# A change to a kernel

A Trainium2 kernel in Tile. Each change is traced through the code before it is run; then its result is given, and at the end why.

## The inputs

From the reference program:

~~~python
kernel_name = 'mk_conv_preact_d4_conv_nhwc96_e064d3'
~~~

The reference program's inputs, by name, type and shape:

~~~text
x: float32 [8, 64, 64, 96]
L0_conv_in_proj_w: float32 [384, 96]
L0_conv_conv_w: float32 [192, 1, 3, 3]
L0_conv_conv_b: float32 [192]
L0_conv_x_proj_w: float32 [4, 48, 192]
L0_conv_dt_proj_w: float32 [4, 192, 16]
L0_conv_dt_proj_b: float32 [4, 192]
L0_conv_A_logs: float32 [768, 16]
L0_conv_Ds: float32 [768]
L0_conv_ln_gamma: float32 [192]
L0_conv_ln_beta: float32 [192]
L0_conv_out_proj_w: float32 [96, 192]
L1_conv_in_proj_w: float32 [384, 96]
L1_conv_conv_w: float32 [192, 1, 3, 3]
L1_conv_conv_b: float32 [192]
L1_conv_x_proj_weight: float32 [4, 38, 192]
L1_conv_dt_projs_weight: float32 [4, 192, 6]
L1_conv_dt_projs_bias: float32 [4, 192]
L1_conv_A_logs: float32 [768, 16]
L1_conv_Ds: float32 [768]
L1_conv_out_norm_w: float32 [192]
L1_conv_out_norm_b: float32 [192]
L1_conv_out_proj_w: float32 [96, 192]
L2_conv_in_proj_w: float32 [384, 96]
L2_conv_conv_w: float32 [192, 1, 3, 3]
L2_conv_conv_b: float32 [192]
L2_conv_x_proj_w: float32 [4, 38, 192]
L2_conv_dt_projs_w: float32 [4, 192, 6]
L2_conv_dt_projs_b: float32 [4, 192]
L2_conv_A_logs: float32 [4, 192, 16]
L2_conv_Ds: float32 [4, 192]
L2_conv_ln_g: float32 [192]
L2_conv_ln_b: float32 [192]
L2_conv_out_proj_w: float32 [96, 192]
L3_conv_W_in: float32 [384, 96]
L3_conv_conv_w: float32 [192, 3]
L3_conv_conv_b: float32 [192]
L3_conv_W_x: float32 [38, 192]
L3_conv_W_dt: float32 [192, 6]
L3_conv_b_dt: float32 [192]
L3_conv_A_log: float32 [192, 16]
L3_conv_D: float32 [192]
L3_conv_W_out: float32 [96, 192]
~~~

## The kernel

This version passes the check below.

~~~python
from contextlib import ExitStack, contextmanager
from types import SimpleNamespace
import numpy as np
import concourse.bass as bass
import concourse.tile as tile
from concourse import mybir
from concourse._compat import with_exitstack
F32 = mybir.dt.float32
AF = mybir.ActivationFunctionType
ALU = mybir.AluOpType
PSUM = bass.MemoryType.PSUM
DRAM = bass.MemoryType.DRAM
NB, H, W, C = 8, 64, 64, 96
L = H * W
DI = 192
NS = 16
NT = 3
NJ = 8
NH = 4
CH = 512
NCH = L // CH
NB4 = 4
GROUP = 3
SEL, IDENT, GROUPS, MEAN = 0, 64, 192, 288
NEGMEAN, CEN_A, CEN_B, ONE, EPS, N_CONST = 416, 544, 672, 736, 737, 738
class Layer:
    def __init__(self, dirs, rank, order, taps, norm):
        self.dirs, self.rank, self.order, self.taps, self.norm = dirs, rank, order, taps, norm
        self.x_rows = 33 + rank if dirs == 1 else 64 + 33 + rank
        at = 0
        for name, n in (
            ("win_x", DI),
            ("win_z", DI),
            ("x_proj", min(dirs, 2) * 2 * self.x_rows),
            ("dt_w", dirs * (DI + NS)),
            ("a_log", dirs * NT * NJ),
            ("d", dirs * 2),
            ("conv_b", 2),
            ("gamma", 2),
            ("beta", 2),
            ("w_out", 2 * C),
        ):
            setattr(self, name, at)
            at += n
        self.width = at
LAYERS = [
    Layer(4, 16, "cross", 9, True),
    Layer(4, 6, "serpentine", 9, True),
    Layer(4, 6, "cross", 9, True),
    Layer(1, 6, "plain", 3, False),
]
W_MAX = max(y.width for y in LAYERS)
def pieces(order, across, c):
    o = 8 * c
    if order != "serpentine":
        if across:
            return [(lambda s: s, lambda y: y[:, :, o : o + 8].rearrange("p h w -> p w h"))]
        return [(lambda s: s, lambda y: y[:, o : o + 8, :])]
    up = slice(63 - o, 55 - o if o < 56 else None, -1)
    if not across:
        return [
            (lambda s: s[:, :, 0::2], lambda y: y[:, o : o + 8, 0::2]),
            (lambda s: s[:, :, 1::2], lambda y: y[:, up, 1::2]),
        ]
    right, left = slice(o, o + 8, 2), slice(o + 1, o + 8, 2)
    mirrored = slice(63 - o, 55 - o if o < 56 else None, -2)
    mirrored_odd = slice(62 - o, 55 - o if o < 56 else None, -2)
    even, odd = slice(0, 64, 2), slice(1, 64, 2)
    turned = "p h w -> p w h"
    return [
        (lambda s: s[:, 0::2, even], lambda y: y[:, even, right].rearrange(turned)),
        (lambda s: s[:, 1::2, even], lambda y: y[:, slice(63, None, -2), left].rearrange(turned)),
        (lambda s: s[:, 0::2, odd], lambda y: y[:, slice(62, None, -2), mirrored].rearrange(turned)),
        (lambda s: s[:, 1::2, odd], lambda y: y[:, odd, mirrored_odd].rearrange(turned)),
    ]
@contextmanager
def tables(tc, name):
    load = tc.keep_in_program_order(tc.nc.scalar.preload_act_table_set(name))
    with tc.issue_after(load.ins):
        yield
@with_exitstack
def kernel_body(ctx: ExitStack, tc: tile.TileContext, x_in, const_in, *rest):
    nc = tc.nc
    packs, convs, x_out = rest[:4], rest[4:8], rest[8]
    def pool(name, bufs, space=None):
        kind = {} if space is None else {"space": space}
        return ctx.enter_context(tc.tile_pool(name=name, bufs=bufs, **kind))
    env = SimpleNamespace(
        packs=packs,
        convs=convs,
        wts=pool("wts", 1),
        big=pool("big", 1),
        hpool=pool("h", 6),
        cpool=pool("c", 3),
        diags=pool("diag", 3),
        upool=pool("u", 4),
        deltas=pool("delta", 6),
        decays=pool("decay", 6),
        turned=pool("turned", 2),
        small=pool("small", 2),
        dram=pool("dram", 2, DRAM),
        ps_b=pool("ps_b", 2, PSUM),
        ps_y=pool("ps_y", 1, PSUM),
        ps_m=pool("ps_m", 2, PSUM),
    )
    env.const = pool("one", 1).tile([128, N_CONST], F32, name="const")
    nc.sync.dma_start(env.const, const_in)
    with tc.For_i(0, x_in.shape[0], 1) as b:
        of = x_in[bass.ds(b, 1)].rearrange("o c l -> (o c) l")
        x = load_x(tc, env, of)
        for n, ly in enumerate(LAYERS):
            if n == len(LAYERS) - 1:
                to = x_out[bass.ds(b, 1)].rearrange("o c l -> (o c) l")
            else:
                to = env.dram.tile([C, L], F32, tag="x", name=f"x_mem{n}")
            x = layer(tc, env, x, of, to, n, ly)
            of = to
def load_x(tc, env, of):
    x = [env.hpool.tile([128, L // 2], F32, tag="h", name="x")[0:C] for _ in range(2)]
    for r in range(2):
        tc.nc.sync.dma_start(x[r], of[:, r * L // 2 : (r + 1) * L // 2])
    return x
def layer(tc, env, x, x_of, x_to, n, ly):
    nc = tc.nc
    const, small, big = env.const, env.small, env.big
    sel = const[:, SEL : SEL + 64]
    ident = const[:, IDENT : IDENT + 128]
    mean_w = const[:, MEAN : MEAN + 128]
    R, K = ly.rank, ly.dirs
    XP = 33 + R
    def mm(name):
        return env.ps_m.tile([128, CH], F32, tag="mm", name=name)
    def wide(name):
        return env.ps_b.tile([128, 2 * CH], F32, tag="dbu", name=name)
    def chunk(c):
        return x[c // 4][:, c % 4 * CH : c % 4 * CH + CH]
    def piece(name):
        return env.deltas.tile([128, CH], F32, tag="delta", name=name)
    w = env.wts.tile([128, W_MAX], F32, tag="w", name=f"w{n}")[:, : ly.width]
    nc.sync.dma_start(w, env.packs[n])
    taps = env.cpool.tile([C, 9 * DI], F32, tag="c", name=f"taps{n}")
    taps = taps[:, : ly.taps * DI].rearrange("p (t d) -> p t d", d=DI)
    nc.sync.dma_start(
        taps.rearrange("p t d -> p (t d)"), env.convs[n].partition_broadcast(C)
    )
    win_x = w[0:C, ly.win_x : ly.win_x + DI]
    nc.vector.tensor_tensor(
        taps, taps, win_x.unsqueeze(1).to_broadcast([C, ly.taps, DI]), ALU.mult
    )
    d = env.wts.tile([128, 2], F32, tag="d", name=f"d{n}")
    for o, np_ in enumerate((128, 64)):
        at = ly.d + o * K
        nc.vector.tensor_reduce(
            d[0:np_, o : o + 1], w[0:np_, at : at + K], mybir.AxisListType.X, ALU.add
        )
    stats = small.tile([C, NCH, 6], F32, name="stats")
    for c in range(NCH):
        nc.vector.bn_stats(stats[:, c, :], chunk(c))
    mv = small.tile([C, 2], F32, name="mv")
    nc.vector.bn_aggr(mv, stats)
    groups = const[0:C, GROUPS : GROUPS + C]
    m_ps = mm("m_ps")
    nc.tensor.matmul(m_ps[0:C, 0:1], groups, mv[:, 0:1], start=True, stop=True)
    mean = small.tile([C, 1], F32, name="mean")
    nc.vector.tensor_copy(mean, m_ps[0:C, 0:1])
    off = small.tile([C, 1], F32, name="off")
    nc.vector.tensor_tensor(off, mv[:, 0:1], mean, ALU.subtract)
    var = small.tile([C, 1], F32, name="var")
    nc.vector.scalar_tensor_tensor(var, off, off, mv[:, 1:2], ALU.mult, ALU.add)
    v_ps = mm("v_ps")
    nc.tensor.matmul(v_ps[0:C, 0:1], groups, var, start=True, stop=True)
    scale = small.tile([C, 1], F32, name="scale")
    with tables(tc, "natural_log_exp_and_others"):
        nc.scalar.activation(scale, v_ps[0:C, 0:1], AF.Ln, bias=const[0:C, EPS : EPS + 1])
        nc.scalar.activation(scale, scale, AF.Exp, scale=-0.5)
    shift = small.tile([C, 1], F32, name="shift")
    nc.vector.scalar_tensor_tensor(shift, mean, -1.0, scale, ALU.mult, ALU.mult)
    image = ly.taps == 9
    xn = big.tile([C, (H + 2) * (W + 2)], F32, tag="big0", name="xn")
    if image:
        xn = xn.rearrange("p (h w) -> p h w", w=W + 2)
        nc.gpsimd.memset(xn[:, 0 :: H + 1, :], 0.0)
        nc.gpsimd.memset(xn[:, 1 : H + 1, 0 :: W + 1], 0.0)
    else:
        nc.gpsimd.memset(xn[:, 0:2], 0.0)
    for c in range(NCH):
        if image:
            to = xn[:, 1 + 8 * c : 9 + 8 * c, 1 : W + 1]
            of = chunk(c).rearrange("p (h w) -> p h w", w=W)
        else:
            to, of = xn[:, 2 + c * CH : 2 + (c + 1) * CH], chunk(c)
        nc.vector.tensor_scalar(to, of, scale, shift, ALU.mult, ALU.add)
    u_mem = [env.dram.tile([DI, L], F32, tag=f"u{o}", name=f"u{o}_{n}") for o in range(min(K, 2))]
    serpentine = ly.order == "serpentine"
    with tables(tc, "silu_and_others"):
        for half, (d0, nd) in enumerate(((0, 128), (128, 64))):
            u0 = [env.hpool.tile([128, L // 2], F32, tag="h", name="u0") for _ in range(2)]
            rows = [
                u0[c // 4][0:nd, c % 4 * CH : c % 4 * CH + CH].rearrange("p (h w) -> p h w", w=W)
                for c in range(NCH)
            ]
            for c0 in range(NCH if half == 0 else NCH // 2):
                both = (c0,) if half == 0 else (c0, c0 + NCH // 2)
                p = mm("conv")
                parts = [p[64 * o : 64 * o + nd] for o in range(len(both))]
                for t in range(ly.taps):
                    for c, part in zip(both, parts):
                        if image:
                            rhs = xn[:, 8 * c + t // 3 : 8 * c + t // 3 + 8, t % 3 : t % 3 + W]
                            out = part.rearrange("p (h w) -> p h w", w=W)
                        else:
                            rhs, out = xn[:, c * CH + t : (c + 1) * CH + t], part
                        nc.tensor.matmul(
                            out,
                            taps[:, t, d0 : d0 + nd],
                            rhs,
                            start=t == 0,
                            stop=t == ly.taps - 1,
                        )
                for o, (c, part) in enumerate(zip(both, parts)):
                    bias = w[64 * o : 64 * o + nd, ly.conv_b + half : ly.conv_b + half + 1]
                    got = part.rearrange("p (h w) -> p h w", w=W)
                    if serpentine:
                        even, odd = slice(0, W, 2), slice(1, W, 2)
                        nc.scalar.activation(
                            rows[c][:, :, even], got[:, :, even], AF.Silu, bias=bias
                        )
                        nc.scalar.activation(
                            rows[NCH - 1 - c][:, ::-1, odd], got[:, :, odd], AF.Silu, bias=bias
                        )
                    else:
                        nc.scalar.activation(rows[c], got, AF.Silu, bias=bias)
                        nc.sync.dma_start(
                            u_mem[0][d0 : d0 + nd, c * CH : (c + 1) * CH],
                            rows[c].rearrange("p h w -> p (h w)"),
                        )
            if serpentine:
                for r in range(2):
                    nc.sync.dma_start(
                        u_mem[0][d0 : d0 + nd, r * L // 2 : (r + 1) * L // 2], u0[r][0:nd]
                    )
            if K > 1:
                for v in range(2):
                    u1 = env.diags.tile([128, L // 2], F32, tag="diag", name="u1")
                    to = u1[0:nd].rearrange("p (w h) -> p w h", h=H)
                    for r in range(2):
                        of = u0[r][0:nd].rearrange("p (h w) -> p w h", w=W)
                        engine = nc.vector if r == 0 else nc.gpsimd
                        here = slice(32 * v, 32 * v + 32)
                        if serpentine:
                            there = slice(63 - 32 * v, 31 - 32 * v if v == 0 else None, -1)
                            up, down = slice(32 * r, 32 * r + 32, 2), slice(32 * r + 1, 32 * r + 32, 2)
                            engine.tensor_copy(to[:, :, up], of[:, here, 0::2])
                            engine.tensor_copy(to[:, :, down], of[:, there, 1::2])
                        else:
                            engine.tensor_copy(to[:, :, 32 * r : 32 * r + 32], of[:, here, :])
                    nc.sync.dma_start(
                        u_mem[1][d0 : d0 + nd, v * L // 2 : (v + 1) * L // 2], u1[0:nd]
                    )
    y_a = big.tile([128, L], F32, tag="big0", name="y_a")
    y_b = big.tile([128, L], F32, tag="big1", name="y_b")
    scans(tc, env, n, ly, w, u_mem, d, (y_a, y_b), mm, wide)
    x = load_x(tc, env, x_of)
    chunks = [slice(c * CH, (c + 1) * CH) for c in range(NCH)]
    halves = [slice(0, 64), slice(64, 128)]
    def single(o, name):
        return env.ps_y.tile([128, CH], F32, tag=f"y{o}", name=name)
    if ly.norm:
        with tables(tc, "natural_log_exp_and_others"):
            neg, cen_a = const[:, NEGMEAN : NEGMEAN + 128], const[:, CEN_A : CEN_A + 128]
            cen_b = const[:, CEN_B : CEN_B + 64]
            for c in range(0, NCH, 2):
                pair = chunks[c : c + 2]
                ca, cb = wide("ca").rearrange("p (o l) -> p o l", o=2), mm("cb")
                for o, s in enumerate(pair):
                    nc.tensor.matmul(ca[:, o], cen_a, y_a[:, s], start=True, stop=False)
                    nc.tensor.matmul(ca[:, o], neg, y_b[:, s], start=False, stop=True)
                for first, weights, y in ((True, neg[:, 0:64], y_a), (False, cen_b, y_b)):
                    for s, at in zip(pair, halves):
                        nc.tensor.matmul(cb[at], weights, y[:, s], start=first, stop=not first)
                sq_b = piece("sq_b")
                nc.scalar.activation(sq_b, cb, AF.Square)
                var = [single(o, "var") for o in range(2)]
                for o in range(2):
                    sq_a = piece("sq_a")
                    nc.scalar.activation(sq_a, ca[:, o], AF.Square)
                    nc.tensor.matmul(var[o], mean_w, sq_a, start=True, stop=False)
                for o, at in enumerate(halves):
                    nc.tensor.matmul(var[o], mean_w[at], sq_b[at], start=False, stop=True)
                for o, (s, at) in enumerate(zip(pair, halves)):
                    rstd = piece("rstd")
                    nc.scalar.activation(rstd, var[o], AF.Ln, bias=const[:, EPS : EPS + 1])
                    nc.scalar.activation(rstd, rstd, AF.Exp, scale=-0.5)
                    nc.vector.tensor_tensor(y_a[:, s], ca[:, o], rstd, ALU.mult)
                    nc.vector.tensor_tensor(y_b[at, pair[0]], cb[at], rstd[at], ALU.mult)
    with tables(tc, "silu_and_others"):
        for c in range(0, NCH, 2):
            pair = chunks[c : c + 2]
            z_a, z_b = wide("z_a").rearrange("p (o l) -> p o l", o=2), mm("z_b")
            xcs = []
            for o in range(2):
                xc = env.decays.tile([128, CH], F32, tag="d_a", name="xc")[0:C]
                nc.gpsimd.tensor_scalar(xc, chunk(c + o), scale, shift, ALU.mult, ALU.add)
                xcs.append(xc)
                at = ly.win_z
                nc.tensor.matmul(z_a[:, o], w[0:C, at : at + 128], xc, start=True, stop=True)
            for xc, at in zip(xcs, halves):
                z_w = w[0:C, ly.win_z + 128 : ly.win_z + DI]
                nc.tensor.matmul(z_b[at], z_w, xc, start=True, stop=True)
            of_b = y_b[:, pair[0]]
            if not ly.norm:
                of_b = mm("whole")
                for s, at in zip(pair, halves):
                    nc.tensor.matmul(of_b[at], sel, y_b[:, s], start=True, stop=True)
            gates = []
            for z, of, half in (
                (z_a[:, 0], y_a[:, pair[0]], 0),
                (z_a[:, 1], y_a[:, pair[1]], 0),
                (z_b, of_b, 1),
            ):
                gate = piece("gate")
                nc.scalar.activation(gate, z, AF.Silu)
                if ly.norm:
                    nc.vector.tensor_scalar(
                        of,
                        of,
                        w[:, ly.gamma + half : ly.gamma + half + 1],
                        w[:, ly.beta + half : ly.beta + half + 1],
                        ALU.mult,
                        ALU.add,
                    )
                nc.vector.tensor_tensor(gate, gate, of, ALU.mult)
                gates.append(gate)
            outs = [single(o, "out")[0:C] for o in range(2)]
            at = ly.w_out
            for o in range(2):
                nc.tensor.matmul(outs[o], w[:, at : at + C], gates[o], start=True, stop=False)
            for o, rows_ in enumerate(halves):
                nc.tensor.matmul(
                    outs[o], w[rows_, at + C : at + 2 * C], gates[2][rows_], start=False, stop=True
                )
            for o in range(2):
                nc.vector.tensor_tensor(chunk(c + o), chunk(c + o), outs[o], ALU.add)
            if c % 4 == 2:
                half = slice(c // 4 * L // 2, (c // 4 + 1) * L // 2)
                nc.sync.dma_start(x_to[:, half], x[c // 4])
    return x
def scans(tc, env, n, ly, w, u_mem, d, ys, mm, wide):
    nc = tc.nc
    const, small = env.const, env.small
    sel = const[:, SEL : SEL + 64]
    ident = const[:, IDENT : IDENT + 128]
    R, K = ly.rank, ly.dirs
    XP = 33 + R
    RS, SL = 6, 24
    def mem(tag, k, rows):
        return env.dram.tile([rows, L], F32, tag=tag, name=f"{tag}{k}_{n}", bufs=2)
    c_mem = {k: mem("cm", k, NS) for k in range(min(K, 2))}
    x_mem = {k: mem("xm", k, XP) for k in range(2, K)}
    c_mem.update(x_mem)
    walk = []
    for k in [0, 2, 1, 3][:K]:
        walk += [(k, c) for c in (range(NCH - 1, -1, -1) if k >= 2 else range(NCH))]
    n_s = len(walk) * RS
    us, dbls, cs, diags, turned, rests, deltas = {}, {}, {}, {}, {}, {}, {}
    inputs, decays, hs, states, sums = {}, {}, {}, {}, {}
    def place(s):
        i, r = divmod(s, RS)
        return i, r // NT, r % NT
    def load_u(i):
        if i >= len(walk):
            return
        k, c = walk[i]
        u = env.upool.tile([128, 2, CH], F32, tag="u", name="u")
        s = slice(c * CH, (c + 1) * CH)
        nc.sync.dma_start(u[:, 0, :], u_mem[k % 2][0:128, s])
        nc.sync.dma_start(u[0:64, 1, :], u_mem[k % 2][128:DI, s])
        us[i] = u
    def project(i, half):
        k = walk[i][0]
        if k >= 2:
            return
        u = us[i]
        if half == 0:
            dbls[i] = mm("x_dbl")[0 : ly.x_rows]
        at = ly.x_proj + (k * 2 + half) * ly.x_rows
        n_ = (128, 64)[half]
        nc.tensor.matmul(
            dbls[i], w[0:n_, at : at + ly.x_rows], u[0:n_, half, :], start=half == 0, stop=half == 1
        )
    def keep_x_dbl(i):
        k, c = walk[i]
        if k >= 2:
            return
        s = slice(c * CH, (c + 1) * CH)
        x_dbl = small.tile([128, CH], F32, tag="x_dbl", name="x_dbl")[0 : ly.x_rows]
        nc.scalar.activation(x_dbl, dbls[i], AF.Identity, bias=const[0 : ly.x_rows, ONE : ONE + 1])
        nc.sync.dma_start(c_mem[k][:, s], x_dbl[0:NS])
        if K > 1:
            nc.sync.dma_start(x_mem[k + 2][:, s], x_dbl[64 : 64 + XP])
        dbls[i] = x_dbl[0:XP]
    def load_x_dbl(i):
        if i >= len(walk):
            return
        k, c = walk[i]
        if k < 2:
            return
        x_dbl = small.tile([128, CH], F32, tag="x_dbl", name="x_dbl")[0:XP]
        nc.sync.dma_start(x_dbl, x_mem[k][:, c * CH : (c + 1) * CH])
        dbls[i] = x_dbl
    def spread_c(i, g):
        k, c = walk[i]
        t = env.cpool.tile([128, NH, CH], F32, tag="c", name="c")
        for half in range(2):
            n0 = half * NJ + g * NH
            of = c_mem[k][n0 : n0 + NH, c * CH : (c + 1) * CH]
            nc.sync.dma_start(t[64 * half : 64 * half + 64], of.partition_broadcast(64))
        cs[i, g] = t
    def block(b, ap):
        return ap[:, b::NB4]
    def turn_v(i, e, b):
        if e == 0 and b == 0:
            for name in ("delta_t", "du_t"):
                turned[i, name] = env.turned.tile([128, NB4, DI], F32, tag=name, name=name)
        if b == 0:
            v = mm("v")[:, 0 : 2 * (DI + NS)]
            turned[i, e, "v"] = v.rearrange("p (b d) -> p b d", b=2)
        at = ly.dt_w + walk[i][0] * (DI + NS)
        nc.tensor.matmul(
            turned[i, e, "v"][:, b],
            block(2 * e + b, dbls[i]),
            w[0:XP, at : at + DI + NS],
            start=True,
            stop=True,
        )
    def turn_u(i, e, b):
        if b == 0:
            turned[i, e, "u"] = mm("u_t")[:, 0 : 2 * DI].rearrange("p (b d) -> p b d", b=2)
        to, u = turned[i, e, "u"], us[i]
        nc.tensor.transpose(to[:, b, 0:128], block(2 * e + b, u[:, 0, :]), ident)
        nc.tensor.transpose(to[:, b, 128:DI], block(2 * e + b, u[0:64, 1, :]), ident[0:64, 0:64])
    def softplus(i, e, part):
        v = turned[i, e, "v"]
        if part == 0:
            rests[i, e] = env.turned.tile([128, 2, DI], F32, tag="rest", name="rest")
            nc.scalar.activation(rests[i, e], v[:, :, 0:DI], AF.Abs)
        elif part == 1:
            nc.scalar.activation(rests[i, e], rests[i, e], AF.Exp, scale=-1.0)
        else:
            nc.scalar.activation(rests[i, e], rests[i, e], AF.Ln, bias=1.0)
    def keep_b(i, e):
        bt = small.tile([128, 2, NS], F32, tag="bt", name="bt", bufs=4)
        nc.scalar.copy(bt, turned[i, e, "v"][:, :, DI:])
        turned[i, e, "b"] = bt
    def delta_of(i, e):
        nc.vector.scalar_tensor_tensor(
            turned[i, "delta_t"][:, 2 * e : 2 * e + 2],
            turned[i, e, "v"][:, :, 0:DI],
            0.0,
            rests.pop((i, e)),
            ALU.max,
            ALU.add,
        )
    def du_of(i, e):
        here = slice(2 * e, 2 * e + 2)
        nc.vector.tensor_tensor(
            turned[i, "du_t"][:, here], turned[i, "delta_t"][:, here], turned[i, e, "u"], ALU.mult
        )
    def diagonal(i, b):
        if b == 0:
            diags[i, 0] = env.diags.tile([128, NB4, NH, 64, 2], F32, tag="diag", name="diag")
        of = turned[i, b // 2, "b"][:, b % 2, 0:NJ].rearrange("p (q j) -> p q j", j=2)
        nc.gpsimd.tensor_tensor(
            diags[i, 0][:, b],
            sel.unsqueeze(1).unsqueeze(3).to_broadcast([128, NH, 64, 2]),
            of.unsqueeze(2).to_broadcast([128, NH, 64, 2]),
            ALU.mult,
        )
    def diagonals(i, first, n_):
        if first == 0:
            diags[i, 1] = env.diags.tile([128, NB4, NH, 64, 2], F32, tag="diag", name="diag")
        for q in range(first, first + n_):
            b, q = divmod(q, NJ)
            nc.scalar.activation(
                diags[i, 1][:, b, q // 2, :, q % 2],
                sel,
                AF.Copy,
                scale=turned[i, b // 2, "b"][:, b % 2, NJ + q : NJ + q + 1],
            )
    def turn_back(i, o, part):
        if part == 0:
            deltas[i, "ps", o] = mm("delta_ps")
        for b in (2 * part, 2 * part + 1):
            of = turned[i, "delta_t"][:, b]
            for half in range(o + 1):
                to = deltas[i, "ps", o][64 * half : 64 * half + 128 // (o + 1)]
                of_ = of[:, 0:128] if o == 0 else of[:, 128:DI]
                nc.tensor.matmul(block(b, to), of_, ident, start=True, stop=True)
    def keep_delta(i, t):
        delta = env.deltas.tile([128, CH], F32, tag="delta", name="delta")
        if t == 2:
            nc.scalar.copy(delta, deltas[i, "ps", 1])
        else:
            for half in range(2):
                of = deltas[i, "ps", 0][64 * t : 64 * t + 64]
                nc.scalar.copy(delta[64 * half : 64 * half + 64], of)
        deltas[i, t] = delta
    def enter(q):
        s, pair = divmod(q, 2)
        if not 0 <= s < n_s:
            return
        i, g, t = place(s)
        p = wide("dbu")
        to = p.rearrange("p (e l b j) -> p e b l j", e=2, b=NB4, j=2)
        du, diag = turned[i, "du_t"], diags[i, g]
        for b in range(NB4):
            for e in range(2):
                rows = slice(64 * e, 64 * e + 64)
                for half in range(2):
                    nc.tensor.matmul(
                        to[64 * half : 64 * half + 64, e, b],
                        du[rows, b, 64 * t : 64 * t + 64],
                        diag[rows, b, 2 * half + pair],
                        start=True,
                        stop=True,
                    )
        inputs[q] = p
    def decay(m):
        s, m4 = divmod(m, NH)
        if not 0 <= s < n_s:
            return
        i, g, t = place(s)
        d_a = env.decays.tile([128, CH], F32, tag="d_a", name="d_a")
        at = (walk[i][0] * NT + t) * NJ + g * NH + m4
        nc.scalar.activation(d_a, deltas[i, t], AF.Exp, scale=neg_a[:, at : at + 1])
        decays[m] = d_a
    def scan(m):
        s, m4 = divmod(m, NH)
        i, g, t = place(s)
        back, first = walk[i][0] >= 2, i % NCH == 0
        if m % (NCH * NT * NJ) == 0:
            states[i // NCH] = small.tile([128, NT * NJ], F32, tag="state", name="state")
        if m4 == 0:
            hs[s] = env.hpool.tile([128, NH, CH], F32, tag="h", name="h")
        flow = slice(None, None, -1) if back else slice(None)
        j = t * NJ + g * NH + m4
        p = inputs[m // 2].rearrange("p (l j) -> p l j", j=2)[:, :, m % 2]
        nc.vector.tensor_tensor_scan(
            hs[s][:, m4, flow],
            decays.pop(m)[:, flow],
            p[:, flow],
            0.0 if first else states[i // NCH][:, j : j + 1],
            ALU.mult,
            ALU.add,
        )
    def keep(s):
        i, g, t = place(s)
        at = t * NJ + g * NH
        last = 0 if walk[i][0] >= 2 else CH - 1
        nc.scalar.copy(states[i // NCH][:, at : at + NH], hs[s][:, :, last])
    def read_out(s):
        i, g, t = place(s)
        nc.gpsimd.tensor_tensor(hs[s], hs[s], cs[i, g], ALU.mult)
    def add_up(i, e):
        g, e = divmod(e, 6)
        if g == 0 and e == 0:
            sums[i] = [env.ps_y.tile([128, CH], F32, tag=f"y{o}", name=f"y{o}_ps") for o in range(2)]
        s = i * RS + g * NT
        if e < 4:
            work = [(0, 0, s, e), (0, 1, s + 1, e)]
        else:
            work = [(1, 0, s + 2, e - 4), (1, 1, s + 2, e - 2)]
        for o, half, of, state in work:
            nc.tensor.matmul(
                sums[i][o][64 * half : 64 * half + 64],
                sel,
                hs[of][:, state, :],
                start=g == 0 and e in (0, 4),
                stop=g == 1 and e in (3, 5),
                skip_group_check=True,
            )
    def close_sums(i, o):
        k, c = walk[i]
        p, y = sums[i][o].rearrange("p (o i) -> p o i", i=W), ys[o]
        y = y.rearrange("p (h w) -> p h w", w=W)
        u_ = us[i][:, o, :].rearrange("p (o i) -> p o i", i=W)
        for of, there in pieces(ly.order, k % 2 == 1, c):
            u, of, there = of(u_), of(p), there(y)
            if k % 2 == 1:
                of = of.rearrange("p w h -> p h w")
                there = there.rearrange("p w h -> p h w")
            if k == 0:
                np_ = (128, 64)[o]
                nc.vector.scalar_tensor_tensor(
                    there[0:np_], u[0:np_], d[0:np_, o : o + 1], of[0:np_], ALU.mult, ALU.add
                )
                if o == 1:
                    nc.scalar.copy(there[64:128], of[64:128])
            else:
                nc.vector.tensor_tensor(there, there, of, ALU.add)
    plan = {
        0: [(load_u, 2)],
        1: [(keep_x_dbl, 1)],
        2: [(turn_v, 1, 0, 0)],
        3: [(turn_v, 1, 0, 1)],
        4: [(keep_b, 1, 0), (softplus, 1, 0, 0)],
        5: [(softplus, 1, 0, 1)],
        6: [(softplus, 1, 0, 2), (diagonal, 1, 0), (turn_u, 1, 0, 0), (spread_c, 1, 0)],
        7: [(turn_u, 1, 0, 1)],
        8: [(delta_of, 1, 0)],
        9: [(turn_v, 1, 1, 0)],
        10: [(diagonal, 1, 1), (turn_v, 1, 1, 1), (close_sums, -1, 0)],
        11: [(keep_b, 1, 1), (softplus, 1, 1, 0)],
        12: [(softplus, 1, 1, 1), (du_of, 1, 0)],
        13: [(softplus, 1, 1, 2), (turn_u, 1, 1, 0), (diagonal, 1, 2)],
        14: [(turn_u, 1, 1, 1), (close_sums, -1, 1)],
        16: [(delta_of, 1, 1), (spread_c, 1, 1)],
        17: [(turn_back, 1, 0, 0), (diagonal, 1, 3)],
        18: [(turn_back, 1, 0, 1), (du_of, 1, 1)],
        19: [(keep_delta, 1, 0), (load_x_dbl, 2)],
        20: [(turn_back, 1, 1, 0), (keep_delta, 1, 1)],
        21: [(turn_back, 1, 1, 1)],
        22: [(project, 2, 0)],
        23: [(project, 2, 1), (keep_delta, 1, 2)],
    }
    done = 0
    for slot, n_ in (
        *((10, 2), (14, 2), (15, 3), (16, 2), (17, 3), (18, 2), (21, 2), (22, 2)),
        *((24, 2), (25, 1), (26, 2), (27, 2), (28, 1), (29, 1), (30, 1), (31, 2), (32, 2)),
    ):
        plan.setdefault(slot % SL, []).append((diagonals, 1 - slot // SL, done, n_))
        done += n_
    with tables(tc, "natural_log_exp_and_others"):
        n_a = K * NT * NJ
        neg_a = env.wts.tile([128, 4 * NT * NJ], F32, tag="neg_a", name=f"neg_a{n}")
        nc.scalar.activation(neg_a[:, :n_a], w[:, ly.a_log : ly.a_log + n_a], AF.Exp)
        nc.vector.tensor_scalar(neg_a[:, :n_a], neg_a[:, :n_a], -1.0, None, ALU.mult)
        E = mybir.EngineType
        with tc.manual_schedule(engines={E.PE, E.DVE, E.Activation, E.Pool}):
            load_u(0)
            project(0, 0)
            project(0, 1)
            for m in range(-SL, (len(walk) + 1) * SL):
                i, slot = divmod(m, SL)
                s = m // NH
                if m % NH == 0 and 0 <= s - 1 < n_s:
                    keep(s - 1)
                    read_out(s - 1)
                if m % 2 == 0:
                    enter(m // 2 + 1)
                if 0 <= m < NH * n_s:
                    scan(m)
                decay(m + 4)
                if slot % 2:
                    of, e = divmod(m - 13, SL)
                    if 0 <= of < len(walk):
                        add_up(of, e // 2)
                for do, ahead, *rest in plan.get(slot, ()):
                    if 0 <= i + ahead < len(walk):
                        do(i + ahead, *rest)
def constants():
    a = np.zeros((128, N_CONST), np.float32)
    for p in range(128):
        a[p, SEL + p % 64] = 1
        a[p, IDENT + p] = 1
    a[32, ONE] = a[96, ONE] = 1
    for p in range(C):
        g = GROUPS + p // GROUP * GROUP
        a[p, g : g + GROUP] = 1 / GROUP
    a[:, MEAN : MEAN + 128] = 1 / DI
    a[:, NEGMEAN : NEGMEAN + 128] = -1 / DI
    a[:, CEN_A : CEN_A + 128] = np.eye(128) - 1 / DI
    a[:, CEN_B : CEN_B + 64] = np.tile(np.eye(64), (2, 1)) - 1 / DI
    a[:, EPS] = 1e-5
    return a
def pack(ly, win, conv_b, x_proj, dt_w, dt_b, a_log, d, w_out, gamma=None, beta=None):
    K, R = ly.dirs, ly.rank
    XP = 33 + R
    a = np.zeros((128, ly.width), np.float32)
    a[0:C, ly.win_x : ly.win_x + DI] = win[:DI].T
    a[0:C, ly.win_z : ly.win_z + DI] = win[DI:].T
    x_proj = x_proj.reshape(K, R + 2 * NS, DI)
    for k in range(K):
        w = x_proj[k].T
        at = ly.x_proj + k % 2 * 2 * ly.x_rows + k // 2 * 64
        for half, rows in enumerate((slice(0, 128), slice(128, DI))):
            to = a[0 : len(w[rows]), at + half * ly.x_rows : at + half * ly.x_rows + XP]
            to[:, 0:NS] = w[rows, R + NS :]
            to[:, NS : 2 * NS] = w[rows, R : R + NS]
            to[:, 33:] = w[rows, :R]
        at = ly.dt_w + k * (DI + NS)
        a[32, at : at + DI] = dt_b.reshape(K, DI)[k]
        a[33:XP, at : at + DI] = dt_w.reshape(K, DI, R)[k].T
        for half in range(2):
            for j in range(NJ):
                a[NS + half * NJ + j, at + DI + j // NH * NJ + half * NH + j % NH] = 1
    a_log = a_log.reshape(K * NT, 64, 2, NJ).transpose(2, 1, 0, 3).reshape(128, -1)
    a[:, ly.a_log : ly.a_log + K * NT * NJ] = a_log
    d = d.reshape(K, DI)
    a[:, ly.d : ly.d + K] = d[:, :128].T
    a[0:64, ly.d + K : ly.d + 2 * K] = d[:, 128:].T
    for v, at in ((conv_b, ly.conv_b), (gamma, ly.gamma), (beta, ly.beta)):
        if v is not None:
            a[:, at] = v[:128]
            a[0:64, at + 1] = a[64:128, at + 1] = v[128:]
    a[:, ly.w_out : ly.w_out + C] = w_out[:, :128].T
    for p in (0, 64):
        a[p : p + 64, ly.w_out + C : ly.w_out + 2 * C] = w_out[:, 128:].T
    return a
_NAMES = [
    ("L0_conv_", "in_proj_w conv_b x_proj_w dt_proj_w dt_proj_b A_logs Ds out_proj_w ln_gamma ln_beta"),
    ("L1_conv_", "in_proj_w conv_b x_proj_weight dt_projs_weight dt_projs_bias A_logs Ds out_proj_w out_norm_w out_norm_b"),
    ("L2_conv_", "in_proj_w conv_b x_proj_w dt_projs_w dt_projs_b A_logs Ds out_proj_w ln_g ln_b"),
    ("L3_conv_", "W_in conv_b W_x W_dt b_dt A_log D W_out"),
]
def layouts(inputs):
    arrays = {"x": inputs["x"].reshape(-1, L, C).transpose(0, 2, 1), "const": constants()}
    for n, (ly, (pre, names)) in enumerate(zip(LAYERS, _NAMES)):
        arrays[f"pack{n}"] = pack(ly, *(inputs[pre + s] for s in names.split()))
    for n, (ly, (pre, _)) in enumerate(zip(LAYERS, _NAMES)):
        arrays[f"conv{n}"] = inputs[pre + "conv_w"].reshape(DI, ly.taps).T.reshape(-1)
    return {f"in_{k}_dram": np.ascontiguousarray(v) for k, v in arrays.items()}
def kernel(**inputs):
    import concourse.bacc as bacc
    from concourse.bass_utils import run_bass_kernel_spmd as run
    inputs = {k: np.asarray(v) for k, v in inputs.items()}
    nc = bacc.Bacc("TRN2", target_bir_lowering=False, num_devices=1)
    arrays = layouts(inputs)
    args = [
        nc.dram_tensor(k, v.shape, mybir.dt.from_np(v.dtype), kind="ExternalInput").ap()
        for k, v in arrays.items()
    ]
    shape = arrays["in_x_dram"].shape
    args.append(nc.dram_tensor("out_0_dram", shape, F32, kind="ExternalOutput").ap())
    with tile.TileContext(nc) as tc:
        kernel_body(tc, *args)
    r = run(nc, [arrays], core_ids=[0])
    got = r.results[0]["out_0_dram"]
    return np.ascontiguousarray(got.transpose(0, 2, 1)).reshape(inputs["x"].shape)
~~~

## The check

Each version is built for the chip and then run in the instruction-level simulator with its race detector on. The run must end, and the outputs must be finite and agree with the reference within bounds. A version can fail by a data race, a semaphore race, a deadlock, NaN or inf, wrong values, a read of memory that it has not written, or a refusal by the build. The simulator fills memory that was never written with NaN and refuses most reads of bytes that still belong to an earlier tile. Tile gives a tile its slot at its first write; tiles of one tag take their slots in the order in which the code first writes them, while other ready work may be reordered; a deadlock over slots is found when the kernel is built. The race detector takes semaphore waits and drains, with what follows from them, as order. Queue order serves between TensorE's matmuls and transposes, except in the row-tile case below; on another engine it does not order a compute instruction's write after an earlier compute instruction's read, whatever the distance. It also counts as data races, when nothing orders them, two engines on one PSUM bank and 32-partition quadrant, reads included; two matmuls from different row tiles of one tiling mode into one bank and quadrant; and two Pool instructions in which different Q7 cores both read or both write the same 16 partitions, the cores being counted from each operand's start partition. A wait on an engine's compute instruction covers its earlier compute instructions. Most reads of SBUF or PSUM bytes last written under another tensor's name are refused, padding included.

## Change 1, to the kernel above

~~~diff
--- before.py
+++ after.py
@@ -36,6 +36,7 @@
             ("a_log", dirs * NT * NJ),
             ("d", dirs * 2),
             ("conv_b", 2),
+            ("conv_w", 2 * taps),
             ("gamma", 2),
             ("beta", 2),
             ("w_out", 2 * C),
@@ -138,14 +139,15 @@
         return env.deltas.tile([128, CH], F32, tag="delta", name=name)
     w = env.wts.tile([128, W_MAX], F32, tag="w", name=f"w{n}")[:, : ly.width]
     nc.sync.dma_start(w, env.packs[n])
+    image = ly.taps == 9
+    by_pe = 128 if image else DI
     taps = env.cpool.tile([C, 9 * DI], F32, tag="c", name=f"taps{n}")
-    taps = taps[:, : ly.taps * DI].rearrange("p (t d) -> p t d", d=DI)
-    nc.sync.dma_start(
-        taps.rearrange("p t d -> p (t d)"), env.convs[n].partition_broadcast(C)
-    )
+    taps = taps[:, : ly.taps * by_pe].rearrange("p (t d) -> p t d", d=by_pe)
+    of = env.convs[n].rearrange("(t d) -> t d", d=DI)[:, 0:by_pe]
+    nc.sync.dma_start(taps, of.partition_broadcast(C))
     win_x = w[0:C, ly.win_x : ly.win_x + DI]
     nc.vector.tensor_tensor(
-        taps, taps, win_x.unsqueeze(1).to_broadcast([C, ly.taps, DI]), ALU.mult
+        taps, taps, win_x[:, 0:by_pe].unsqueeze(1).to_broadcast([C, ly.taps, by_pe]), ALU.mult
     )
     d = env.wts.tile([128, 2], F32, tag="d", name=f"d{n}")
     for o, np_ in enumerate((128, 64)):
@@ -175,7 +177,6 @@
         nc.scalar.activation(scale, scale, AF.Exp, scale=-0.5)
     shift = small.tile([C, 1], F32, name="shift")
     nc.vector.scalar_tensor_tensor(shift, mean, -1.0, scale, ALU.mult, ALU.mult)
-    image = ly.taps == 9
     xn = big.tile([C, (H + 2) * (W + 2)], F32, tag="big0", name="xn")
     if image:
         xn = xn.rearrange("p (h w) -> p h w", w=W + 2)
@@ -192,79 +193,140 @@
         nc.vector.tensor_scalar(to, of, scale, shift, ALU.mult, ALU.add)
     u_mem = [env.dram.tile([DI, L], F32, tag=f"u{o}", name=f"u{o}_{n}") for o in range(min(K, 2))]
     serpentine = ly.order == "serpentine"
+    halves = [slice(0, 64), slice(64, 128)]
+    widths = ((0, 128), (128, 64))
+    def single(o, name):
+        return env.ps_y.tile([128, CH], F32, tag=f"y{o}", name=name)
+    def as_rows(ap):
+        return ap.rearrange("p (h w) -> p h w", w=W)
+    u0 = [[env.hpool.tile([128, L // 2], F32, tag="h", name="u0") for _ in range(2)] for _ in range(2)]
+    def rows(half, c):
+        return as_rows(u0[half][c // 4][0 : widths[half][1], c % 4 * CH : c % 4 * CH + CH])
+    def activate(half, c, of, o=0):
+        d0, nd = widths[half]
+        bias = w[64 * o : 64 * o + nd, ly.conv_b + half : ly.conv_b + half + 1]
+        got = as_rows(of[64 * o : 64 * o + nd])
+        if serpentine:
+            even, odd = slice(0, W, 2), slice(1, W, 2)
+            nc.scalar.activation(
+                rows(half, c)[:, :, even], got[:, :, even], AF.Silu, bias=bias
+            )
+            nc.scalar.activation(
+                rows(half, NCH - 1 - c)[:, ::-1, odd], got[:, :, odd], AF.Silu, bias=bias
+            )
+        else:
+            nc.scalar.activation(rows(half, c), got, AF.Silu, bias=bias)
+            nc.sync.dma_start(
+                u_mem[0][d0 : d0 + nd, c * CH : (c + 1) * CH],
+                u0[half][c // 4][0:nd, c % 4 * CH : c % 4 * CH + CH],
+            )
+    def by_taps(half, both):
+        d0, nd = widths[half]
+        p = mm("conv")
+        for t in range(ly.taps):
+            for o, c in enumerate(both):
+                part = p[64 * o : 64 * o + nd]
+                if image:
+                    rhs = xn[:, 8 * c + t // 3 : 8 * c + t // 3 + 8, t % 3 : t % 3 + W]
+                    part = as_rows(part)
+                else:
+                    rhs = xn[:, c * CH + t : (c + 1) * CH + t]
+                nc.tensor.matmul(
+                    part, taps[:, t, d0 : d0 + nd], rhs, start=t == 0, stop=t == ly.taps - 1
+                )
+        for o, c in enumerate(both):
+            activate(half, c, p, o)
+    def by_columns(half):
+        d0, nd = widths[half]
+        for v in range(2):
+            u1 = env.diags.tile([128, L // 2], F32, tag="diag", name="u1")
+            to = u1[0:nd].rearrange("p (w h) -> p w h", h=H)
+            for r in range(2):
+                of = u0[half][r][0:nd].rearrange("p (h w) -> p w h", w=W)
+                engine = nc.vector if r == 0 else nc.gpsimd
+                here = slice(32 * v, 32 * v + 32)
+                if serpentine:
+                    there = slice(63 - 32 * v, 31 - 32 * v if v == 0 else None, -1)
+                    up, down = slice(32 * r, 32 * r + 32, 2), slice(32 * r + 1, 32 * r + 32, 2)
+                    engine.tensor_copy(to[:, :, up], of[:, here, 0::2])
+                    engine.tensor_copy(to[:, :, down], of[:, there, 1::2])
+                else:
+                    engine.tensor_copy(to[:, :, 32 * r : 32 * r + 32], of[:, here, :])
+            nc.sync.dma_start(
+                u_mem[1][d0 : d0 + nd, v * L // 2 : (v + 1) * L // 2], u1[0:nd]
+            )
+    def by_rows(half):
+        d0, nd = widths[half]
+        for r in range(2):
+            nc.sync.dma_start(
+                u_mem[0][d0 : d0 + nd, r * L // 2 : (r + 1) * L // 2], u0[half][r][0:nd]
+            )
     with tables(tc, "silu_and_others"):
-        for half, (d0, nd) in enumerate(((0, 128), (128, 64))):
-            u0 = [env.hpool.tile([128, L // 2], F32, tag="h", name="u0") for _ in range(2)]
-            rows = [
-                u0[c // 4][0:nd, c % 4 * CH : c % 4 * CH + CH].rearrange("p (h w) -> p h w", w=W)
-                for c in range(NCH)
-            ]
-            for c0 in range(NCH if half == 0 else NCH // 2):
-                both = (c0,) if half == 0 else (c0, c0 + NCH // 2)
-                p = mm("conv")
-                parts = [p[64 * o : 64 * o + nd] for o in range(len(both))]
-                for t in range(ly.taps):
-                    for c, part in zip(both, parts):
-                        if image:
-                            rhs = xn[:, 8 * c + t // 3 : 8 * c + t // 3 + 8, t % 3 : t % 3 + W]
-                            out = part.rearrange("p (h w) -> p h w", w=W)
-                        else:
-                            rhs, out = xn[:, c * CH + t : (c + 1) * CH + t], part
-                        nc.tensor.matmul(
-                            out,
-                            taps[:, t, d0 : d0 + nd],
-                            rhs,
-                            start=t == 0,
-                            stop=t == ly.taps - 1,
+        if not image:
+            for c in range(NCH):
+                by_taps(0, (c,))
+            for c in range(NCH // 2):
+                by_taps(1, (c, c + NCH // 2))
+        else:
+            xin = big.tile([128, 2, 34, W + 2], F32, tag="big1", name="xin")
+            nc.gpsimd.memset(xin[:, :, :, 0 :: W + 1], 0.0)
+            nc.gpsimd.memset(xin[:, 0, 0, :], 0.0)
+            nc.gpsimd.memset(xin[0:64, 1, 0, :], 0.0)
+            nc.gpsimd.memset(xin[64:128, 1, 33, :], 0.0)
+            def project(half, rows_):
+                n_, p = len(rows_[0]), wide("xin")[:, 0:CH]
+                d0, nd = widths[half]
+                for o, r in enumerate(rows_):
+                    nc.tensor.matmul(
+                        as_rows(p[64 * o : 64 * o + nd, 0 : n_ * W]),
+                        win_x[:, d0 : d0 + nd],
+                        xn[:, r[0] + 1 : r[0] + 1 + n_, 1 : W + 1],
+                        start=True,
+                        stop=True,
+                    )
+                return as_rows(p[:, 0 : n_ * W])
+            def keep(half, c, p):
+                nc.scalar.copy(xin[:, half, 1 + 8 * c : 9 + 8 * c, 1 : W + 1], p)
+            def by_sums(engine, half, c, acc):
+                for t in range(9):
+                    of = xin[:, half, 8 * c + t // 3 : 8 * c + t // 3 + 8, t % 3 : t % 3 + W]
+                    at = ly.conv_w + 9 * half + t
+                    if t == 0:
+                        engine.tensor_scalar(as_rows(acc), of, w[:, at : at + 1], None, ALU.mult)
+                    else:
+                        engine.scalar_tensor_tensor(
+                            as_rows(acc), of, w[:, at : at + 1], as_rows(acc), ALU.mult, ALU.add
                         )
-                for o, (c, part) in enumerate(zip(both, parts)):
-                    bias = w[64 * o : 64 * o + nd, ly.conv_b + half : ly.conv_b + half + 1]
-                    got = part.rearrange("p (h w) -> p h w", w=W)
-                    if serpentine:
-                        even, odd = slice(0, W, 2), slice(1, W, 2)
-                        nc.scalar.activation(
-                            rows[c][:, :, even], got[:, :, even], AF.Silu, bias=bias
-                        )
-                        nc.scalar.activation(
-                            rows[NCH - 1 - c][:, ::-1, odd], got[:, :, odd], AF.Silu, bias=bias
-                        )
-                    else:
-                        nc.scalar.activation(rows[c], got, AF.Silu, bias=bias)
-                        nc.sync.dma_start(
-                            u_mem[0][d0 : d0 + nd, c * CH : (c + 1) * CH],
-                            rows[c].rearrange("p h w -> p (h w)"),
-                        )
+            edge = project(1, (range(32, 33), range(31, 32)))
+            nc.scalar.copy(xin[0:64, 1, 33:34, 1 : W + 1], edge[0:64])
+            nc.scalar.copy(xin[64:128, 1, 0:1, 1 : W + 1], edge[64:128])
+            nc.scalar.copy(xin[:, 0, 33:34, 1 : W + 1], project(0, (range(32, 33),)))
+            for c in range(4):
+                keep(1, c, project(1, (range(8 * c, 8 * c + 8), range(32 + 8 * c, 40 + 8 * c))))
+                keep(0, c, project(0, (range(8 * c, 8 * c + 8),)))
+            for c in range(4):
+                if c < 3:
+                    acc_p = piece("acc_p")
+                    by_sums(nc.gpsimd, 0, c, acc_p)
+                    activate(0, c, acc_p)
+                acc = single(c % 2, "acc")
+                by_sums(nc.vector, 1, c, acc)
+                for o in range(2):
+                    activate(1, c + 4 * o, acc, o)
+                by_taps(0, (c + 4,))
+            acc = single(0, "acc")
+            by_sums(nc.vector, 0, 3, acc)
+            activate(0, 3, acc)
+        for half in (1, 0):
             if serpentine:
-                for r in range(2):
-                    nc.sync.dma_start(
-                        u_mem[0][d0 : d0 + nd, r * L // 2 : (r + 1) * L // 2], u0[r][0:nd]
-                    )
+                by_rows(half)
             if K > 1:
-                for v in range(2):
-                    u1 = env.diags.tile([128, L // 2], F32, tag="diag", name="u1")
-                    to = u1[0:nd].rearrange("p (w h) -> p w h", h=H)
-                    for r in range(2):
-                        of = u0[r][0:nd].rearrange("p (h w) -> p w h", w=W)
-                        engine = nc.vector if r == 0 else nc.gpsimd
-                        here = slice(32 * v, 32 * v + 32)
-                        if serpentine:
-                            there = slice(63 - 32 * v, 31 - 32 * v if v == 0 else None, -1)
-                            up, down = slice(32 * r, 32 * r + 32, 2), slice(32 * r + 1, 32 * r + 32, 2)
-                            engine.tensor_copy(to[:, :, up], of[:, here, 0::2])
-                            engine.tensor_copy(to[:, :, down], of[:, there, 1::2])
-                        else:
-                            engine.tensor_copy(to[:, :, 32 * r : 32 * r + 32], of[:, here, :])
-                    nc.sync.dma_start(
-                        u_mem[1][d0 : d0 + nd, v * L // 2 : (v + 1) * L // 2], u1[0:nd]
-                    )
+                by_columns(half)
     y_a = big.tile([128, L], F32, tag="big0", name="y_a")
     y_b = big.tile([128, L], F32, tag="big1", name="y_b")
     scans(tc, env, n, ly, w, u_mem, d, (y_a, y_b), mm, wide)
     x = load_x(tc, env, x_of)
     chunks = [slice(c * CH, (c + 1) * CH) for c in range(NCH)]
-    halves = [slice(0, 64), slice(64, 128)]
-    def single(o, name):
-        return env.ps_y.tile([128, CH], F32, tag=f"y{o}", name=name)
     if ly.norm:
         with tables(tc, "natural_log_exp_and_others"):
             neg, cen_a = const[:, NEGMEAN : NEGMEAN + 128], const[:, CEN_A : CEN_A + 128]
@@ -673,7 +735,7 @@
     a[:, CEN_B : CEN_B + 64] = np.tile(np.eye(64), (2, 1)) - 1 / DI
     a[:, EPS] = 1e-5
     return a
-def pack(ly, win, conv_b, x_proj, dt_w, dt_b, a_log, d, w_out, gamma=None, beta=None):
+def pack(ly, conv_w, win, conv_b, x_proj, dt_w, dt_b, a_log, d, w_out, gamma=None, beta=None):
     K, R = ly.dirs, ly.rank
     XP = 33 + R
     a = np.zeros((128, ly.width), np.float32)
@@ -699,6 +761,10 @@
     d = d.reshape(K, DI)
     a[:, ly.d : ly.d + K] = d[:, :128].T
     a[0:64, ly.d + K : ly.d + 2 * K] = d[:, 128:].T
+    conv_w = conv_w.reshape(DI, ly.taps)
+    a[:, ly.conv_w : ly.conv_w + ly.taps] = conv_w[:128]
+    for p in (0, 64):
+        a[p : p + 64, ly.conv_w + ly.taps : ly.conv_w + 2 * ly.taps] = conv_w[128:]
     for v, at in ((conv_b, ly.conv_b), (gamma, ly.gamma), (beta, ly.beta)):
         if v is not None:
             a[:, at] = v[:128]
@@ -716,7 +782,9 @@
 def layouts(inputs):
     arrays = {"x": inputs["x"].reshape(-1, L, C).transpose(0, 2, 1), "const": constants()}
     for n, (ly, (pre, names)) in enumerate(zip(LAYERS, _NAMES)):
-        arrays[f"pack{n}"] = pack(ly, *(inputs[pre + s] for s in names.split()))
+        arrays[f"pack{n}"] = pack(
+            ly, inputs[pre + "conv_w"], *(inputs[pre + s] for s in names.split())
+        )
     for n, (ly, (pre, _)) in enumerate(zip(LAYERS, _NAMES)):
         arrays[f"conv{n}"] = inputs[pre + "conv_w"].reshape(DI, ly.taps).T.reshape(-1)
     return {f"in_{k}_dram": np.ascontiguousarray(v) for k, v in arrays.items()}
~~~

### Trace

1. The diff, hunk by hunk.
- `Layer`: `conv_w`, `2 * taps` columns, is added after `conv_b`, and later offsets move.
- `taps`: narrowed to `by_pe` = 128 channels for image layers and 192 otherwise, loaded by a 3-D broadcast DMA, pool tag `c`.
- `image` moves up.
- Conv section: four `u0` tiles of tag `h` are created at once. The helpers `activate`, `by_taps`, `by_columns` and `by_rows` are new. A new `xin` [128, 2, 34, 66] has tag `big1`. `project` writes PSUM tag `dbu`, and `keep` copies on ScalarE. `by_sums` runs on GpSimd into `acc_p` (SBUF, tag `delta`) and on VectorE into `acc` (PSUM, tags `y0`, `y1`).
- `halves` and `single` move up.
- `pack` and `layouts` fill `conv_w`.

2. Packing. `conv_w.reshape(DI, ly.taps)` puts channels 0-127 in columns `conv_w..+taps` on all partitions. Channels 128-191 go in the next `taps` columns, on partitions 0-63 and again on 64-127. `at = ly.conv_w + 9 * half + t` reads exactly these. The argument order of `pack` matches the call. `w` grows by 72 bytes per partition.

3. `taps`. The source is [9, 128] with row step 192, broadcast to 96 partitions, and its last dim is a contiguous 512 bytes. Image layers call only `by_taps(0, (c + 4,))`, which reads columns 0:128. Layer 3 has `by_pe` = 192 and calls both halves, so every index is inside.

4. Slots of tag `h` (6). Is there a slot deadlock? Live at once: 2 `x` tiles and 4 `u0` tiles, which makes 6. The `x` tiles are last read by the normalising `tensor_scalar`, and `x = load_x(...)` replaces them after the scans. In non-serpentine layers the first writes come in the order `u0[0][0]` (chunk 0), `u0[1][0]`, `u0[1][1]`, `u0[0][1]` (chunk 4). All four fit without waiting on one another.

5. Size of `xin`: 2·34·66·4 = 17952 bytes, against 16384 for `y_b`, so `big1` grows by 1568. SBUF sum in bytes per partition:
- `w`: layer 0 width is 192+192+452+832+96+8+2+18+2+2+192 = 1988, giving 7952. `d` pads to 32, `neg_a` is 384.
- `big0` 17424, `big1` 17952.
- `h` 6·8192 = 49152, `c` 3·8192 = 24576, `diag` 3·8192 = 24576.
- `u` 4·4096 = 16384, `delta` 12288, `d_a` 12288.
- `turned` 2·(3072+3072+1536) = 15360.
- `small`: `x_dbl` 4096, `bt` 512, `stats` 384, `state` 192, six small tags about 384, together 5568.
- `const` 2952.

The total is about 206,890 with little padding left out. The Trainium skill, "SBUF — State Buffer", gives about 208 KiB usable, which is 212,992, so roughly 6,000 bytes remain. No PSUM tag is new: 4 + 2 + 2 = 8 banks.

6. Coverage of `xin`. Half 0 holds image rows -1..32 as rows 0..33. Row 0 is zeroed, rows 1-32 come from `keep(0, c, …)`, and row 33 comes from `project(0, (range(32, 33),))`. Half 1 on partitions 0-63 has the same layout, with row 33 from `edge[0:64]` (image row 32). On partitions 64-127, row 0 is `edge[64:128]` (image row 31), rows 1-32 are image rows 32-63, and row 33 is zeroed. Columns 0 and 65 are zeroed everywhere. `by_sums` reads rows 0-9 at c = 0, rows 8-17 at c = 1 and rows 24-33 at c = 3, columns 0-65. Every byte read has a writer under the name `xin`.

7. `project`. `xn[:, r[0] + 1 : …]` undoes the padding row. The output has at most 512 columns, in the first bank of a `wide` tile. For half 1 the two matmuls write partitions 0-63 and 64-127 with the same 96 contraction rows. These are column tiles of one row tile, each with `start=True`, in different quadrants. The copies read only written partitions: `edge` has 64 columns on both halves. The projection is linear and has no bias, so the zero padding of `xin` equals the projected zero padding of `xn`.

8. Chunks. Half 0: chunks 0-2 on GpSimd, 3 on VectorE, 4-7 by `by_taps`. Half 1: chunks c and c+4 through `activate(1, c + 4 * o, acc, o)`, with bias partitions `64 * o` matching the input. All 16 pieces are written. In the serpentine layer the odd columns go to chunk 7-c, so each `u0` is complete before `by_rows`.

9. The memsets on GpSimd. `xin[:, :, :, 0 :: W + 1]` and the three row memsets overlap at the corner columns, so Tile draws write-after-write waits between those. The new case is `nc.gpsimd.memset(xin[64:128, 1, 33, :], 0.0)`, which starts at partition 64. Counting from the start partition, cores 0-3 write partitions 64-127, while `xin[:, 0, 0, :]` writes those partitions with cores 4-7. Their bytes are disjoint. Both wait on the first memset, but no data edge joins the second to the fourth. The check counts two Pool instructions with different cores writing the same 16 partitions as a race. Whether Tile adds a wait for this case is not in the printed lines, so a race is possible here.

10. `by_sums` on VectorE. `acc` is fp32 PSUM. Each `scalar_tensor_tensor` has one SBUF tensor, one SBUF pointer scalar and one PSUM tensor input. The Trainium skill, "PSUM — Partial Sum Buffer", allows VectorE at most one PSUM tensor input and 4-byte writes, and both hold. All operands start at partition 0. The ScalarE reads of `acc` are data dependants in the same tile. Later matmuls into `y0` and `y1` open with `start=True`.

11. `by_sums(nc.gpsimd, 0, c, acc_p)`. All operands are in SBUF from partition 0, so the PSUM ban on GpSimd is respected. At t = 0 it issues `tensor_scalar` with a pointer scalar. At t = 1..8 it issues `engine.scalar_tensor_tensor` with `engine` = `nc.gpsimd`: two tensors, a pointer scalar and two ops. Is that instruction available on this engine? In the kernel before the change every `scalar_tensor_tensor` is on `nc.vector`, and GpSimd runs only `memset`, `tensor_copy`, `tensor_tensor` and `tensor_scalar`. The Trainium skill, "VectorE: DVE Perf Modes", names it among VectorE instructions. For GpSimd the Trainium skill does not say. A version is built for the chip before it is simulated, and this operand-to-engine pairing is first met at layer 0, c = 0, t = 1.

12. Weighing. Indices, coverage, slots and space close in steps 2-8 and 10. Two suspicions stay open. The GpSimd `scalar_tensor_tensor` of step 11 is an instruction documented only for VectorE. If it is illegal, it fails at the build on every schedule, before any simulation. The memset race of step 9 comes second, needs the run, and depends on a wait Tile may add. The forecast is a refusal by the build, with a pass next in likelihood and a Pool data race after that.

Verdict before the run: the build refuses it (chance of passing: 36 in 100).

### Result

The version was refused by the build.

~~~text
ValueError: I-214: Engine Pool is invalid for TensorScalarPtr instruction. Must be DVE. A scalar_tensor_tensor runs only on the Vector engine (DVE), and the compiler refuses the program. Use nc.vector.scalar_tensor_tensor
  line 804, in kernel: kernel_body(tc, *args)
  line 117, in kernel_body: x = layer(tc, env, x, of, to, n, ly)
  line 310, in layer: by_sums(nc.gpsimd, 0, c, acc_p)
  line 297, in by_sums: engine.scalar_tensor_tensor(
~~~

## Trying a fix

Step 11 found it. Pool is refused for TensorScalarPtr, which is `engine.scalar_tensor_tensor` at line 297, reached from `by_sums(nc.gpsimd, 0, c, acc_p)` at line 310. A repair keeps these sums on GpSimd, using its `tensor_scalar` and `tensor_tensor`; the VectorE calls stay fused.

~~~diff
--- before.py
+++ after.py
@@ -288,5 +288,5 @@
             def keep(half, c, p):
                 nc.scalar.copy(xin[:, half, 1 + 8 * c : 9 + 8 * c, 1 : W + 1], p)
-            def by_sums(engine, half, c, acc):
+            def by_sums(engine, half, c, acc, fused=True):
                 for t in range(9):
                     of = xin[:, half, 8 * c + t // 3 : 8 * c + t // 3 + 8, t % 3 : t % 3 + W]
@@ -294,4 +294,8 @@
                     if t == 0:
                         engine.tensor_scalar(as_rows(acc), of, w[:, at : at + 1], None, ALU.mult)
+                    elif not fused:
+                        term = piece("term")
+                        engine.tensor_scalar(as_rows(term), of, w[:, at : at + 1], None, ALU.mult)
+                        engine.tensor_tensor(acc, acc, term, ALU.add)
                     else:
                         engine.scalar_tensor_tensor(
@@ -308,5 +312,5 @@
                 if c < 3:
                     acc_p = piece("acc_p")
-                    by_sums(nc.gpsimd, 0, c, acc_p)
+                    by_sums(nc.gpsimd, 0, c, acc_p, fused=False)
                     activate(0, c, acc_p)
                 acc = single(c % 2, "acc")
~~~

GpSimd now gets only instruction kinds it already runs in the passing kernel. Each `term` uses a `delta` slot of the same size, so the space total is unchanged; its add frees it, and `acc_p` holds one of the 6 slots until its activation, so no slot cycle forms. All operands start at partition 0. The main risk is the one in step 9: the memset from partition 64 may race with `xin[:, 0, 0, :]`, which this build error hid. Chance of passing: 66 in 100.

The patched version passed the check.

The run confirms that the program builds and passes with the tap sums of chunks 0-2 of half 0 still on GpSimd; it was not run on a chip. The patch cures the fault for the check. It gives up only the fused form there: each of the taps 1 to 8 takes two Pool instructions and a `term` tile. The forecast's risk, a race of the memset from partition 64, was not reported. The printed code shows no other place to mend.

## Why change 1 failed

The rule that decides the case comes from the message: `scalar_tensor_tensor` runs only on the Vector engine. Before the change each such call was written on `nc.vector`, so no helper could hand it to another engine. At t = 0 the call to `engine.tensor_scalar` goes through, which is why the build stops only at the second tap.

On a chip. The build refuses this version, so no program exists and nothing reaches a chip.

The trace in hindsight. Step 11 decided it, naming the right call at layer 0, c = 0, t = 1. It inferred the limit from which engine each call used before; the message supplies the rule.

Step 4 is false in part: "In non-serpentine layers the first writes come in the order `u0[0][0]`…, `u0[1][0]`" holds for layers 0 and 2. Layer 3 writes `u0[0][0]`, `u0[0][1]`, `u0[1][0]`, `u0[1][1]`. The count of 6 slots stands.

Step 9 left open whether Tile adds a wait. The patched version leaves the `xin` memsets unchanged and passed with no race reported, which closes that doubt for the check.

To carry over. When a helper takes the engine as a parameter, or work moves from VectorE to GpSimd, check every instruction in the helper against each engine passed in: `scalar_tensor_tensor` builds only on `nc.vector`.
